# A change to a kernel

A Trainium2 kernel in raw Bass. Each change is traced through the code before it is run; then its result is given, and at the end why.

## The inputs

The reference program's inputs, by name, type and shape:

~~~text
L0_attn_x: float32 [4, 512, 128]
L0_attn_Wq: float32 [128, 128]
L0_attn_Wk: float32 [8, 128]
L0_attn_Wv: float32 [8, 128]
L0_attn_Wf: float32 [128, 128]
L0_attn_bf: float32 [128]
L0_ffn_gate_kernel: float32 [128, 16]
L0_ffn_gate_bias: float32 [16]
L0_ffn_w_gate: float32 [16, 128, 64]
L0_ffn_w_up: float32 [16, 128, 64]
L0_ffn_w_down: float32 [16, 64, 128]
L0_ffn_sw_gate: float32 [128, 128]
L0_ffn_sw_up: float32 [128, 128]
L0_ffn_sw_down: float32 [128, 128]
~~~

## The kernel

This version passes the check below. Parts that the changes do not touch are left out, as marked.

~~~python
from contextlib import ExitStack
import concourse.bass as bass
from concourse import mybir
ALU = mybir.AluOpType
ACT = mybir.ActivationFunctionType
AX = mybir.AxisListType
F32 = mybir.dt.float32
F32R = mybir.dt.float32r
BF16 = mybir.dt.bfloat16
P = 128
NB, SEQ, D = 4, 512, 128
NT = SEQ // P
E, M = 16, 64
CH = E * M // P + 1
NP2 = CH - 1
GROUPS, TOP_GROUPS, TOP_K, ROUTE_SCALE = 4, 2, 4, 2.5
HD, WINDOW = 8, 32
QB = 64
NBLK = SEQ // QB
EPS = 1e-5
UNITS = 2 * NB
LAG = 2
TICKS = NBLK + 3
CHUNK_TICKS = [0, 1, 2, 3, 5, 6, 7, 9, 10]
X_COLUMNS = {True: 4, False: 2}
LOGITS = {True: 4, False: 3}
XA_COLUMNS = {True: 8, False: 6}
Y_DONE = {True: 1, False: 0}
Y_ROWS = {True: 2, False: 1}
X_ADD = {True: 3, False: 1}
X_NORM = {True: 0, False: 0}
XA_NORM = {True: 4, False: 3}
DOWNS = {True: {3: (0,), 4: (1, 2), 5: (3,), 6: (4,), 7: (5,), 8: (6,)}, False: {e: (e - 2,) for e in range(2, CH)}}
HIDS = 5
ROUTE_STEPS = 23
ROUTE_ATTN = {5: (1, 1, 2), 6: (1, 1, 2), 7: (1, 1, 2), 8: (2, 2, 2), 9: (1, 1, 2), 10: (1, 0, 0)}
ROUTE_ALONE = {4: (1, 2, 2), 5: (1, 2, 2), 6: (1, 2, 2), 7: (1, 2, 2), 8: (1, 2, 0)}
PICKED = -1e30
ALONE = {0: 0, 1: 1, UNITS - 2: 2, UNITS - 1: 3}
def key_start(i):
    return min(max(QB * i - WINDOW, 0), SEQ - P)
def mask_kind(i):
    return 0 if i == 0 else 2 if i == NBLK - 1 else 1
def macaron(nc, x, wg, wu, wd, gk, gbias, wq, wk, wv, wf, ident_in, mask_in, sel_in, tri_in, beta_in, out):
    ctx = ExitStack()
    with ctx:
        def sb(name, shape, dt=F32):
            return ctx.enter_context(nc.sbuf_tensor(name, shape, dt))
        def ps(name, shape):
            return ctx.enter_context(nc.psum_tensor(name, shape, F32))
        def sem(name):
            return ctx.enter_context(nc.semaphore(name))
        X = sb("X", [P, UNITS, NT, D])
        wg_raw = sb("wg_raw", [P, CH * P])
        wu_raw = sb("wu_raw", [P, CH * P])
        wg_hi, wg_lo = sb("wg_hi", [P, CH * P], F32R), sb("wg_lo", [P, CH * P], F32R)
        wu_hi, wu_lo = sb("wu_hi", [P, CH * P], F32R), sb("wu_lo", [P, CH * P], F32R)
        wd_sb = sb("wd_sb", [P, CH, D])
        wd_hi, wd_lo = sb("wd_hi", [P, CH, D], F32R), sb("wd_lo", [P, CH, D], F32R)
        gk_raw = sb("gk_raw", [P, E])
        gk_parts = sb("gk_parts", [P, 2, E], F32R)
        gbias_sb = sb("gbias_sb", [P, E])
        wq_raw = sb("wq_raw", [P, D])
        wq_scaled = sb("wq_scaled", [P, D])
        wk_raw = sb("wk_raw", [P, HD])
        wv_raw = sb("wv_raw", [P, HD])
        wq_hi, wq_lo = sb("wq_hi", [P, 4, P], F32R), sb("wq_lo", [P, 4, P], F32R)
        wk_hi, wk_lo = sb("wk_hi", [P, P], F32R), sb("wk_lo", [P, P], F32R)
        wv_parts = sb("wv_parts", [P, 2, HD], F32R)
        v_lo = sb("v_lo", [P, NBLK, HD])
        wf_sb = sb("wf_sb", [P // 2 + 1, 2, D])
        ident = sb("ident", [P, P])
        ident_bf = sb("ident_bf", [P, P], BF16)
        mask_raw = sb("mask_raw", [P, 3, P])
        mask = sb("mask", [P, 3, P], BF16)
        sel_raw = sb("sel_raw", [P, NP2, P])
        sel = sb("sel", [P, NP2, P], F32R)
        tri = sb("tri", [P, GROUPS, GROUPS])
        beta = sb("beta", [P, 2])
        half = sb("half", [P, NT])
        eps = sb("eps", [P, NT])
        one = sb("one", [P, 1])
        pause = sb("pause", [P, 1])
        pool_pause = sb("pool_pause", [P, NT])
        stats = sb("stats", [P, NT, 6])
        mv = sb("mv", [P, NT, 2])
        amv = sb("amv", [P, NT, 2])
        var_eps = sb("var_eps", [P, NT])
        rstd = sb("rstd", [P, NT])
        x_centred = sb("x_centred", [P, NT, D])
        xn = sb("xn", [P, NT, D])
        xt_next_hi, xt_next_lo = sb("xt_next_hi", [P, SEQ], F32R), sb("xt_next_lo", [P, SEQ], F32R)
        xt_hi, xt_lo = sb("xt_hi", [P, SEQ], F32R), sb("xt_lo", [P, SEQ], F32R)
        xa_hi, xa_lo = sb("xa_hi", [P, SEQ], F32R), sb("xa_lo", [P, SEQ], F32R)
        r_exp = sb("r_exp", [P, NT, E])
        r_logit_lo = sb("r_logit_lo", [P, NT, E])
        r_logit = sb("r_logit", [P, NT, E])
        r_den = sb("r_den", [P, NT, E])
        r_score = sb("r_score", [P, NT, E])
        r_choice = sb("r_choice", [P, NT, E])
        r_pair = sb("r_pair", [P, NT * GROUPS, 6])
        r_group = sb("r_group", [P, NT, GROUPS])
        r_gt = sb("r_gt", [P, NT, GROUPS, GROUPS])
        r_eq = sb("r_eq", [P, NT, GROUPS, GROUPS])
        r_eq_tri = sb("r_eq_tri", [P, NT, GROUPS, GROUPS])
        r_before = sb("r_before", [P, NT, GROUPS, GROUPS])
        r_rank = sb("r_rank", [P, NT * GROUPS])
        r_masked = sb("r_masked", [P, NT, E + 8 - TOP_K])
        r_top8 = sb("r_top8", [P, NT, 8])
        r_left = sb("r_left", [P, NT, E + 8 - TOP_K])
        r_w = sb("r_w", [P, NT, E])
        r_sum = sb("r_sum", [P, NT])
        r_sum_eps = sb("r_sum_eps", [P, NT])
        r_inv = sb("r_inv", [P, NT])
        r_comb = sb("r_comb", [P, NT, E])
        comb = sb("comb", [P, NT, P])
        comb_t = sb("comb_t", [P, SEQ], F32R)
        th = sb("th", [P, 2, SEQ])
        sg = sb("sg", [P, 2, SEQ])
        gu = sb("gu", [P, 2, SEQ])
        c_sb = sb("c_sb", [P, 2, SEQ])
        hid = sb("hid", [P, HIDS, SEQ])
        hid_hi, hid_lo = sb("hid_hi", [P, HIDS, SEQ], F32R), sb("hid_lo", [P, HIDS, SEQ], F32R)
        y_sb = sb("y_sb", [P, SEQ])
        qk_hi = sb("qk_hi", [P, 2, SEQ], F32R)
        q_rep = sb("q_rep", [P, 2, NBLK, 2, QB], F32R)
        k_all = sb("k_all", [P, SEQ], F32R)
        k_diag = sb("k_diag", [P, 4, SEQ], F32R)
        v_one = sb("v_one", [P, NBLK, 32])
        neg_max = sb("neg_max", [P, 8])
        prob = sb("prob", [P, 2, 8, P])
        prob_t = sb("prob_t", [P, 2, 8, P])
        o_inv = sb("o_inv", [P, 8])
        o_norm = sb("o_norm", [P, 8, HD])
        o_raw = sb("o_raw", [P, 2 * P])
        o_t = sb("o_t", [P // 2 + 1, 2, SEQ])
        pG, pU, pA, pY = ps("pG", [P, SEQ]), ps("pU", [P, SEQ]), ps("pA", [P, SEQ]), ps("pY", [P, SEQ])
        pS0, pS1, pT, pO = ps("pS0", [P, SEQ]), ps("pS1", [P, SEQ]), ps("pT", [P, SEQ]), ps("pO", [P, SEQ])
        BACK = 2 * P
        qk_banks = [pS1, pT, pO, pS1, pS0]
        k_bank, v_bank = pS1, pT
        x_in = [sem(f"x_in{b}") for b in range(NB)]
# ... lines 143 to 147 left out
        first_centred = sem("first_centred")
        stats_done, mv_done, eps_done, rstd_done, centred_done, xn_done = (
            sem(n) for n in ("stats_done", "mv_done", "eps_done", "rstd_done", "centred_done", "xn_done"))
        astats_done, amv_done, aeps_done, arstd_done, acentred_done, axn_done = (
            sem(n) for n in ("astats_done", "amv_done", "aeps_done", "arstd_done", "acentred_done", "axn_done"))
        xt_psum, xt_hi_done, xt_lo_done = sem("xt_psum"), sem("xt_hi_done"), sem("xt_lo_done")
        xa_psum, xa_hi_done, xa_lo_done = sem("xa_psum"), sem("xa_hi_done"), sem("xa_lo_done")
        logits_psum, logits_lo_done, logits_done = sem("logits_psum"), sem("logits_lo_done"), sem("logits_done")
        gate_exp_done, route_step = sem("gate_exp_done"), sem("route_step")
# ... lines 157 to 172 left out
        WGP = 3
        WPC = CH * P // WGP
        def odd(u, attn, e):
            return not attn and (e % 2 == 1) != (u in (0, UNITS - 1))
        def g_bank(u, attn, e):
            return pS0 if odd(u, attn, e) else pG
        def u_bank(u, attn, e):
            return pS1 if odd(u, attn, e) else pU
        def c_bank(attn, e):
            return pT if not attn and e % 2 else pA
        def prep_bank(attn):
            return pA if attn else pO
        def wait(eng, s, per, index, k):
            n = index * per + k
            if not isinstance(n, int) or n > 0:
                eng.wait_ge(s, n)
        def wait_apart(eng, s, per, index, k):
            if isinstance(index, int):
                wait(eng, s, per, index, k)
            else:
                n = eng.snap(index * per + k)
                eng.wait_ge(zeroed, 9)
                eng.wait_ge(s, n)
        def schedule(attn):
            if attn:
                return [(t, CHUNK_TICKS.index(t) if t in CHUNK_TICKS else None) for t in range(TICKS)]
            return [(t, t) for t in range(CH)]
        def later_attention(u):
            return not isinstance(u, int) or LAG < u <= LAG + NB
        def downs_before(e):
            return e - HIDS + 1 if e >= HIDS else max(c + 1 for c in range(CH) if c % HIDS == e) - CH
        def after_alone(u):
            return isinstance(u, int) and u - 1 in ALONE
        def q_heads(w, c):
            h0 = 8 * (c % 2) + 4 * (c // 2)
            return w[:, HD * h0:HD * (h0 + 4)].rearrange("p (j d) -> p j d", d=HD).unsqueeze(2)\
                .to_broadcast([P, 4, 4, HD])
        def units(eng, unit):
            unit(0, False, False, False)
            unit(1, False, True, False)
            unit(2, True, True, False)
            with eng.Fori(3, 5) as u:
                unit(u, True, True, False)
            unit(5, True, False, False)
            unit(6, False, False, False)
            unit(7, False, False, True)
        block = ctx.enter_context(nc.Block())
        @block.sync
        def _(sp):
            x_t = x.rearrange("(u t p) d -> u p t d", p=P, t=NT)
            out_t = out.rearrange("(u t p) d -> u p t d", p=P, t=NT)
            sp.dma_start(X[:, 0], x_t[0]).then_inc(x_in[0], 16)
            sp.dma_start(ident[:], ident_in).then_inc(ident_loaded, 16)
            sp.dma_start(tri[:], tri_in).then_inc(const_in, 16)
            sp.dma_start(gk_raw[:], gk).then_inc(route_in, 16)
            sp.dma_start(gbias_sb[:], gbias).then_inc(route_in, 16)
            sp.dma_start(wg_raw[:], wg).then_inc(wg_in, 16)
            sp.dma_start(wu_raw[:], wu).then_inc(wu_in, 16)
            sp.dma_start(sel_raw[:], sel_in).then_inc(const_in, 16)
            sp.dma_start(wd_sb[:], wd).then_inc(wd_in, 16)
            for b in range(1, NB):
                sp.dma_start(X[:, b], x_t[b]).then_inc(x_in[b], 16)
            sp.dma_start(mask_raw[:], mask_in).then_inc(attn_w_in, 16)
            sp.dma_start(beta[:], beta_in).then_inc(attn_w_in, 16)
            sp.dma_start(wq_raw[:], wq).then_inc(attn_w_in, 16)
            sp.dma_start(wk_raw[:], wk).then_inc(attn_w_in, 16)
            sp.dma_start(wv_raw[:], wv).then_inc(attn_w_in, 16)
            sp.dma_start(wf_sb[:], wf).then_inc(attn_w_in, 16)
            for u in range(NB, UNITS - 1):
                sp.wait_ge(x_added, u + 1)
                sp.dma_start(out_t[u - NB], X[:, u]).then_inc(out_done, 16)
            for h in range(2):
                sp.wait_ge(x_added, UNITS + h)
                half_tiles = slice(h * NT // 2, (h + 1) * NT // 2)
                sp.dma_start(out_t[NB - 1][:, half_tiles], X[:, UNITS - 1, half_tiles]).then_inc(out_done, 16)
            sp.wait_ge(out_done, 16 * (NB + 1))
        @block.gpsimd
        def _(pool):
            pool.memset(half[:], -0.5).then_inc(zeroed, 1)
            pool.memset(eps[:], EPS).then_inc(zeroed, 1)
            pool.memset(one[:], 1.0).then_inc(zeroed, 1)
            pool.memset(r_masked[:], PICKED).then_inc(zeroed, 1)
            pool.memset(comb[:], 0.0).then_inc(zeroed, 1)
            def rstd_of(mv, mv_sem, eps_sem, rstd_sem, run):
                wait(pool, mv_sem, NT, run, NT)
                pool.tensor_tensor(var_eps[:], mv[:, :, 1], eps[:], ALU.add).then_inc(eps_sem, 1)
                wait(pool, eps_sem, 1, run, 1)
                pool.tensor_tensor(rstd[:], var_eps[:], half[:], ALU.pow).then_inc(rstd_sem, 1)
            pool.wait_ge(zeroed, 2)
            rstd_of(mv, mv_done, eps_done, rstd_done, 0)
            pool.memset(v_one[:], 0.0).then_inc(zeroed, 1)
            pool.memset(k_diag[:].bitcast(F32), 0.0).then_inc(zeroed, 1)
            pool.wait_ge(zeroed, 7)
            pool.memset(o_t[P // 2:P // 2 + 1, :, :], 1.0).then_inc(zeroed, 1)
            pool.wait_ge(zeroed, 8)
            pool.memset(v_one[:, :, HD:HD + 1], 1.0).then_inc(zeroed, 1)
            for n in range(1, WGP):
                cols = slice(n * WPC, (n + 1) * WPC)
                pool.wait_ge(w_hi_done, 2 + 2 * n)
                pool.tensor_tensor(wg_lo[:, cols], wg_raw[:, cols], wg_hi[:, cols].bitcast(F32), ALU.subtract)\
                    .then_inc(w_lo_late, 1)
                pool.wait_ge(w_hi_done, 3 + 2 * n)
                pool.tensor_tensor(wu_lo[:, cols], wu_raw[:, cols], wu_hi[:, cols].bitcast(F32), ALU.subtract)\
                    .then_inc(w_lo_late, 1)
            def normalize(slot, mv, centred_sem, xn_sem, rstd_sem, run, first_run):
                wait(pool, rstd_sem, 1, run, 1)
                pool.tensor_tensor(x_centred[:], X[:, slot], mv[:, :, 0:1].to_broadcast([P, NT, D]), ALU.subtract)\
                    .then_inc(centred_sem, 1)
                wait(pool, centred_sem, 1, run, 1 - first_run)
                pool.tensor_tensor(xn[:], x_centred[:], rstd[:].unsqueeze(2).to_broadcast([P, NT, D]), ALU.mult)\
                    .then_inc(xn_sem, 1)
            def unit(u, attn, next_attn, last):
                if isinstance(u, int) and u == LAG - 1:
                    pool.wait_ge(wd_hi_done, 1)
                    pool.tensor_tensor(wd_lo[:], wd_sb[:], wd_hi[:].bitcast(F32), ALU.subtract).then_inc(wd_lo_done, 1)
                for t, e in schedule(attn):
                    if t == X_NORM[attn] and not last:
                        rstd_of(mv, mv_done, eps_done, rstd_done, u + 1)
                        normalize(u + 1, mv, centred_done, xn_done, rstd_done, u + 1, 1)
                    if not attn and e < NP2:
                        wait(pool, gu_done, NP2, u, e + 1)
                        wait(pool, c_copied, NP2, ALONE[u], e + 1)
                        wait(pool, down_done, CH, u, downs_before(e))
                        pool.tensor_tensor(hid[:, e % HIDS, :], gu[:, e % 2, :], c_sb[:, e % 2, :], ALU.mult)\
                            .then_inc(hid_done, 1)
                    if not attn and e == CH - 1:
                        wait(pool, shared_done, 1, ALONE[u], 1)
                        pool.tensor_tensor(pool_pause[:], half[:], half[:], ALU.add).then_inc(hid_done, 1)
                    if attn and e is not None:
                        wait(pool, hid_done, CH, u, e + 1)
                        pool.tensor_tensor(hid_hi[:, e % HIDS, :], hid[:, e % HIDS, :],
                                           one[:].to_broadcast([P, SEQ]), ALU.mult).then_inc(hid_hi_done, 1)
                        wait(pool, hid_hi_done, CH, u - LAG, e + 1)
                        pool.tensor_tensor(hid_lo[:, e % HIDS, :], hid[:, e % HIDS, :],
                                           hid_hi[:, e % HIDS, :].bitcast(F32), ALU.subtract).then_inc(hid_lo_done, 1)
                    if t == XA_NORM[attn] and next_attn:
                        rstd_of(amv, amv_done, aeps_done, arstd_done, u - 1)
                        normalize(u - 1, amv, acentred_done, axn_done, arstd_done, u - 1, 0)
            units(pool, unit)
        @block.scalar
        def _(act):
            def next_x(run, bank):
                wait(act, xt_psum, 1, run, 1)
                act.activation(xt_next_hi[:], bank[:], ACT.Copy).then_inc(xt_hi_done, 1)
            def logits_lo(run, bank):
                wait(act, logits_psum, 1, run, 1)
                act.activation(r_logit_lo[:], bank[:, 0:NT * 2 * E].rearrange("p (t h e) -> p t h e", t=NT, h=2)
                               [:, :, 1, :], ACT.Copy).then_inc(logits_lo_done, 1)
            def gate_exp(run):
                wait(act, logits_done, 1, run, 1)
                act.activation(r_exp[:], r_logit[:], ACT.Exp, scale=-1.0).then_inc(gate_exp_done, 1)
            act.wait_ge(route_in, 32)
            act.activation(gk_parts[:, 0], gk_raw[:], ACT.Copy).then_inc(w_hi_done, 1)
            next_x(0, pO)
            def weights_hi(n):
                cols = slice(n * WPC, (n + 1) * WPC)
                act.wait_ge(wg_in, 16)
                act.activation(wg_hi[:, cols], wg_raw[:, cols], ACT.Copy).then_inc(w_hi_done, 1)
                act.wait_ge(wu_in, 16)
                act.activation(wu_hi[:, cols], wu_raw[:, cols], ACT.Copy).then_inc(w_hi_done, 1)
            def constants():
                act.wait_ge(wd_in, 16)
                act.activation(wd_hi[:], wd_sb[:], ACT.Copy).then_inc(wd_hi_done, 1)
                act.wait_ge(attn_w_in, 6 * 16)
                act.activation(ident_bf[:], ident[:], ACT.Copy).then_inc(consts_ready, 1)
                act.activation(mask[:], mask_raw[:], ACT.Copy).then_inc(consts_ready, 1)
                act.mul(wq_scaled[:], wq_raw[:], float(HD) ** -0.5).then_inc(wq_scaled_done, 1)
                act.wait_ge(wq_scaled_done, 1)
                for c in range(4):
                    act.activation(wq_hi[:, c, :].rearrange("p (j r d) -> p j r d", j=4, r=4), q_heads(wq_scaled, c),
                                   ACT.Copy).then_inc(attn_hi_done, 1)
                act.activation(wk_hi[:].rearrange("p (r d) -> p r d", d=HD),
                               wk_raw[:].unsqueeze(1).to_broadcast([P, P // HD, HD]), ACT.Copy).then_inc(attn_hi_done, 1)
                act.activation(wv_parts[:, 0], wv_raw[:], ACT.Copy).then_inc(attn_hi_done, 1)
            def move_x_hi(run):
                wait(act, xt_hi_done, 1, run, 1)
                wait(act, u_psum, CH, run, 0)
                act.activation(xt_hi[:], xt_next_hi[:].bitcast(F32), ACT.Copy).then_inc(xt_moved_hi, 1)
            weights_hi(0)
            move_x_hi(0)
            logits_lo(0, pO)
            gate_exp(0)
            weights_hi(1)
            weights_hi(2)
            def unit(u, attn, next_attn, last):
                a = u - LAG
                first = isinstance(u, int) and u == 0
                prep = prep_bank(attn)
                def tanh(e):
                    wait(act, g_psum, CH, u, e + 1)
                    wait(act, sg_done, CH, u, e - 1 if e else 0)
                    act.activation(th[:, e % 2], g_bank(u, attn, e)[:], ACT.Tanh, scale=0.5).then_inc(tanh_done, 1)
                def qk_high(n):
                    wait(act, qk_psum, 5, a, n + 1)
                    wait(act, qk_done, 5, a, max(n - 1, 0))
                    act.activation(qk_hi[:, n % 2, :], qk_banks[n][:], ACT.Copy).then_inc(qk_hi_done, 1)
                def copy_probs(i, h):
                    wait(act, t_psum, 2 * NBLK, a, 2 * i + h + 1)
                    wait(act, o_psum, NBLK, a, i - 1)
                    act.activation(prob_t[:, i % 2, 4 * h:4 * h + 4, :], pT[:].rearrange("p (s k) -> p s k", s=4),
                                   ACT.Copy).then_inc(t_copied, 1)
                def exps(i, h):
                    wait(act, max_done, 2 * NBLK, a, 2 * i + h + 1)
                    wait(act, t_psum, 2 * NBLK, a, 2 * i + h - 3)
                    for s in range(4 * h, 4 * h + 4):
                        ins = act.activation(prob[:, i % 2, s, :], (pS0, pS1)[h][:, P * (s % 4):P * (s % 4 + 1)],
                                             ACT.Exp, bias=neg_max[:, s:s + 1])
                    ins.then_inc(exp_done, 1)
                def combine_columns():
                    wait(act, comb_psum, 1, u, 1)
                    act.activation(comb_t[:], prep[:], ACT.Copy).then_inc(comb_t_done, 1)
                def copy_y():
                    wait(act, down_done, CH, u, 0)
                    act.activation(y_sb[:], pY[:], ACT.Copy).then_inc(y_copied, 1)
                def output_columns(b, i):
                    wait(act, ot_psum, NBLK, b, i + 1)
                    act.activation(o_t[0:P // 2, :, QB * i:QB * (i + 1)],
                                   pG[0:P // 2, 0:P].rearrange("p (c q) -> p c q", c=2),
                                   ACT.Copy).then_inc(ot_copied, 1)
                for t, e in schedule(attn):
# ... lines 393 to 414 left out
                    if t == X_COLUMNS[attn] and not last:
                        next_x(u + 1, prep)
                    if t == XA_COLUMNS[attn] and next_attn:
                        wait(act, xa_psum, 1, u - 1, 1)
                        act.activation(xa_hi[:], prep[:], ACT.Copy).then_inc(xa_hi_done, 1)
                    if not attn and e < NP2:
                        wait(act, c_psum, NP2, u, e + 1)
# ... lines 422 to 440 left out
                    if attn and 3 <= t < NBLK + 3:
                        wait(act, o_psum, NBLK, a, t - 2)
                        act.activation(o_raw[:], pO[:, 0:BACK], ACT.Copy).then_inc(o_copied, 1)
                    if attn and 4 <= t < NBLK + 3:
                        output_columns(a, t - 4)
# ... lines 446 to 451 left out
                    if t == LOGITS[attn] and not last:
                        logits_lo(u + 1, prep)
                    if attn and 3 <= t < NBLK + 2:
                        copy_probs(t - 2, 1)
# ... lines 456 to 465 left out
        def _(dve):
            def wait_by_memset(s, per, index, k):
                wait(dve, s, per, index, k)
                if not isinstance(index, int):
                    dve.memset(pause[:], 0.0)
            def layernorm(slot, sems, run):
                s_stats, s_mv, to = sems
                for t in range(NT):
                    dve.bn_stats(stats[:, t, :], X[:, slot, t, :]).then_inc(s_stats, 1)
                wait_by_memset(s_stats, NT, run, NT)
                for t in range(NT):
                    dve.bn_aggr(to[:, t, :], stats[:, t, :]).then_inc(s_mv, 1)
            F_LN = (stats_done, mv_done, mv)
            A_LN = (astats_done, amv_done, amv)
# ... lines 480 to 549 left out
            def route_part(run, attn, t, m):
                parts = [(tick, n, count) for tick, counts in (ROUTE_ATTN if attn else ROUTE_ALONE).items()
                         for n, count in enumerate(counts)]
                done = sum(count for tick, n, count in parts if (tick, n) < (t, m))
                here = sum(count for tick, n, count in parts if (tick, n) == (t, m))
                for k in range(done + 1, done + here + 1):
                    route(run, k)
            def next_x_lo(run, bank):
                wait(dve, xt_hi_done, 1, run, 1)
                dve.tensor_tensor(xt_next_lo[:], bank[:], xt_next_hi[:].bitcast(F32), ALU.subtract)\
                   .then_inc(xt_lo_done, 1)
            dve.wait_ge(x_in[0], 16)
# ... lines 562 to 564 left out
            dve.wait_ge(mv_done, NT)
            dve.tensor_tensor(x_centred[:], X[:, 0], mv[:, :, 0:1].to_broadcast([P, NT, D]), ALU.subtract)\
               .then_inc(first_centred, 1)
            dve.wait_ge(first_centred, 1)
            dve.wait_ge(rstd_done, 1)
            dve.tensor_tensor(xn[:], x_centred[:], rstd[:].unsqueeze(2).to_broadcast([P, NT, D]), ALU.mult)\
               .then_inc(xn_done, 1)
            next_x_lo(0, pO)
            def sum_logits(run, bank):
                wait(dve, logits_lo_done, 1, run, 1)
                dve.tensor_tensor(r_logit[:], bank[:, 0:NT * 2 * E].rearrange("p (t h e) -> p t h e", t=NT, h=2)
                                  [:, :, 0, :], r_logit_lo[:], ALU.add).then_inc(logits_done, 1)
            def move_x_lo(run):
                wait(dve, xt_lo_done, 1, run, 1)
                wait(dve, u_psum, CH, run, 0)
                dve.tensor_copy(xt_lo[:], xt_next_lo[:].bitcast(F32)).then_inc(xt_moved_lo, 1)
# ... lines 581 to 587 left out
            move_x_lo(0)
            sum_logits(0, pO)
            def unit(u, attn, next_attn, last):
                a = u - LAG
# ... lines 592 to 607 left out
                def q_part(c):
                    n = c if c < 3 else 4
                    wait(dve, qk_hi_done, 5, a, n + 1)
                    dve.scalar_tensor_tensor(q_rep[:, c // 2, :, c % 2, :],
                                             qk_hi[:, n % 2, :].bitcast(F32).rearrange("p (i q) -> p i q", q=QB),
                                             beta[:, 0:1], qk_banks[n][:].rearrange("p (i q) -> p i q", q=QB),
                                             ALU.mult, ALU.add).then_inc(qk_done, 1)
                def k_part():
                    wait(dve, qk_hi_done, 5, a, 4)
                    dve.scalar_tensor_tensor(k_all[:], qk_hi[:, 1, :].bitcast(F32), beta[:, 1:2], k_bank[:],
                                             ALU.mult, ALU.add).then_inc(qk_done, 1)
                    for j in (2, 3):
                        rows = slice(32 * j, 32 * j + 32)
                        wait(dve, qk_done, 5, a, 4)
                        dve.tensor_copy(k_diag[rows, j, :], k_all[rows, :].bitcast(F32)).then_inc(k_diag_done, 1)
                def chunk_gate(e):
                    wait(dve, tanh_done, CH, u, e + 1)
                    if e == 0 and after_alone(u):
                        dve.wait_ge(shared_done, ALONE[u - 1] + 1)
                    dve.scalar_tensor_tensor(sg[:, e % 2, :], th[:, e % 2], 1.0, g_bank(u, attn, e)[:], ALU.add, ALU.mult)\
                       .then_inc(sg_done, 1)
                def chunk_up(e):
                    wait(dve, sg_done, CH, u, e + 1)
                    wait(dve, u_psum, CH, u, e + 1)
                    up = u_bank(u, attn, e)
                    if e == CH - 1:
                        wait(dve, down_done, CH, u, downs_before(e))
                        dve.scalar_tensor_tensor(hid[:, e % HIDS, :], sg[:, e % 2, :], 0.5, up[:], ALU.mult, ALU.mult)\
                           .then_inc(hid_done if attn else shared_done, 1)
                    else:
                        wait(dve, hid_done, CH, u, e - 1)
                        dve.scalar_tensor_tensor(gu[:, e % 2, :], sg[:, e % 2, :], 0.5, up[:], ALU.mult, ALU.mult)\
                           .then_inc(gu_done, 1)
                def chunk_weight(e):
                    if e == 0 and isinstance(u, int):
                        wait(dve, hid_done, CH, u, 0)
                    wait(dve, gu_done, NP2, u, e + 1)
                    wait(dve, c_psum, NP2, u, e + 1)
                    wait(dve, down_done, CH, u, downs_before(e))
                    dve.tensor_tensor(hid[:, e % HIDS, :], gu[:, e % 2, :], c_bank(attn, e)[:], ALU.mult)\
                       .then_inc(hid_done, 1)
                def negated_max(i, h):
                    wait(dve, s_psum, 2 * NBLK, a, 2 * i + h + 1)
                    wait(dve, exp_done, 2 * NBLK, a, 2 * i + h - 1)
                    dve.tensor_reduce(neg_max[:, 4 * h:4 * h + 4], (pS0, pS1)[h][:].rearrange("p (s k) -> p s k", s=4),
                                      AX.X, ALU.max, negate=True).then_inc(max_done, 1)
                def add_output():
                    wait(dve, y_back, 1, u, 0)
                    dve.scalar_tensor_tensor(X[:, u - 1].rearrange("p t d -> p (t d)"), pO[:], 0.5,
                                             X[:, u - 1].rearrange("p t d -> p (t d)"), ALU.mult, ALU.add)\
                       .then_inc(x_added, 1)
                def next_layernorm():
                    if isinstance(u, int) and u + 1 < NB:
                        dve.wait_ge(x_in[u + 1], 16)
                    else:
                        wait_apart(dve, attn_added, 1, u, 2 - NB)
                    layernorm(u + 1, F_LN, u + 1)
                first = isinstance(u, int) and u == 0
                prep = prep_bank(attn)
                for t, e in schedule(attn):
                    if attn and t == 0:
# ... lines 669 to 705 left out
                    if t == X_COLUMNS[attn] and not last:
                        next_x_lo(u + 1, prep)
                    if t == XA_COLUMNS[attn] and next_attn:
                        wait(dve, xa_hi_done, 1, u - 1, 1)
                        dve.tensor_tensor(xa_lo[:], prep[:], xa_hi[:].bitcast(F32), ALU.subtract)\
                           .then_inc(xa_lo_done, 1)
                    if attn and 2 <= t < NBLK + 1:
                        negated_max(t - 1, 1)
                    if not last:
                        route_part(u + 1, attn, t, 1)
                    if attn and t == 0:
                        q_part(3)
                        wait(dve, v_lo_done, 1, a, 1)
                        wait(dve, o_psum, NBLK, a, 0)
                        dve.tensor_tensor(v_one[:, :, 0:HD], v_bank[:, 0:NBLK * 2 * HD]
                                          .rearrange("p (i h d) -> p i h d", h=2, d=HD)[:, :, 0, :], v_lo[:],
                                          ALU.add).then_inc(v_done, 1)
                    if attn and e is not None and e < NP2:
                        chunk_weight(e)
                    if not attn and t == X_ADD[attn] and not first:
                        add_output()
                    o_all = pO[:, BACK:2 * BACK].rearrange("p (s r) -> p s r", r=32)
                    if attn and 3 <= t < NBLK + 3:
                        wait(dve, back_psum, NBLK, a, t - 2)
                        dve.reciprocal(o_inv[:], o_all[:, :, HD]).then_inc(o_inv_done, 1)
                    if not last:
                        route_part(u + 1, attn, t, 2)
                    if attn and 3 <= t < NBLK + 3:
                        wait(dve, o_inv_done, NBLK, a, t - 2)
                        wait(dve, ot_psum, NBLK, a, t - 3)
                        dve.tensor_tensor(o_norm[:], o_all[:, :, 0:HD], o_inv[:].unsqueeze(2)
                                          .to_broadcast([P, 8, HD]), ALU.mult).then_inc(o_norm_done, 1)
                    if t == LOGITS[attn] and not last:
                        sum_logits(u + 1, prep)
                    if isinstance(u, int) and u == 1 and e == 2:
                        attention_weights_lo()
                    if t == X_NORM[attn] and first:
                        next_layernorm()
                    if t == XA_NORM[attn] and next_attn:
                        wait_apart(dve, x_added, 1, u, 0)
                        layernorm(u - 1, A_LN, u - 1)
            units(dve, unit)
            for h in range(2):
                tiles = X[:, UNITS - 1, h * NT // 2:(h + 1) * NT // 2].rearrange("p t d -> p (t d)")
                dve.wait_ge(y_back, UNITS + h)
                dve.scalar_tensor_tensor(tiles, (pO, pT)[h][:, 0:SEQ // 2], 0.5, tiles, ALU.mult, ALU.add)\
                   .then_inc(x_added, 1)
        @block.tensor
        def _(pe):
            def three(dst, w_hi, w_lo, x_hi, x_lo, start=True):
                pe.matmul(dst, w_hi, x_hi, start=start, stop=False)
                pe.matmul(dst, w_lo, x_hi, start=False, stop=False)
                return pe.matmul(dst, w_hi, x_lo, start=False, stop=True)
            def to_columns(bank, done, xn_sem, run):
                wait(pe, xn_sem, 1, run, 1)
                for t in range(NT):
                    ins = pe.transpose(bank[:, P * t:P * (t + 1)], xn[:, t, :], ident[:])
                ins.then_inc(done, 1)
            def logits(run, bank):
                wait(pe, xt_hi_done, 1, run, 1)
                wait(pe, xt_lo_done, 1, run, 1)
                for t in range(NT):
                    tok = slice(P * t, P * (t + 1))
                    dst = bank[:, 2 * E * t:2 * E * (t + 1)]
                    parts = gk_parts[:].rearrange("p h e -> p (h e)")
                    pe.matmul(dst, xt_next_hi[:, tok], parts, start=True, stop=False)
                    ins = pe.matmul(dst, xt_next_lo[:, tok], parts, start=False, stop=True)
                ins.then_inc(logits_psum, 1)
            def down(n, e, split, first_unit=False):
                if split:
                    wait(pe, hid_lo_done, CH, n - LAG, e + 1)
                else:
                    wait(pe, hid_done, CH, n, e + 1)
                if e == 0:
                    wait(pe, y_copied, 1, n, 0)
                if first_unit and e == 0:
                    pe.wait_ge(wd_in, 16)
                start, stop = e == 0, e == CH - 1
                if split:
                    pe.matmul(pY[:], wd_hi[:, e, :], hid_hi[:, e % HIDS, :], start=start, stop=False)
                    pe.matmul(pY[:], wd_lo[:, e, :], hid_hi[:, e % HIDS, :], start=False, stop=False)
                    pe.matmul(pY[:], wd_hi[:, e, :], hid_lo[:, e % HIDS, :], start=False, stop=stop)\
                      .then_inc(down_done, 1)
                else:
                    pe.matmul(pY[:], wd_sb[:, e, :], hid[:, e % HIDS, :], start=start, stop=stop).then_inc(down_done, 1)
            def y_to_rows(n, bank):
                wait(pe, y_copied, 1, n, 1)
                wait(pe, x_added, 1, n, 0)
                for s in range(NT):
                    ins = pe.transpose(bank[:, P * s:P * (s + 1)], y_sb[:, P * s:P * (s + 1)], ident[:])
                ins.then_inc(y_back, 1)
            pe.wait_ge(zeroed, 5)
            for _ in range(3):
                pe.matmul(pY[:], comb[:, 0, :], comb[:].rearrange("p t k -> p (t k)"), start=True, stop=True)
            pe.wait_ge(ident_loaded, 16)
            to_columns(pO, xt_psum, xn_done, 0)
            pe.wait_ge(w_hi_done, 1)
            pe.wait_ge(w_lo_done, 1)
            logits(0, pO)
            def unit(u, attn, next_attn, last):
                a = u - LAG
                first = isinstance(u, int) and u == 0
                prep = prep_bank(attn)
                def gate(t, e):
                    if attn and t >= 5:
                        wait(pe, ot_copied, NBLK, a, t - 4)
                    if e == 0:
                        wait(pe, xt_moved_hi, 1, u, 1)
                        wait(pe, xt_moved_lo, 1, u, 1)
                        if after_alone(u) and not attn:
                            wait(pe, sg_done, CH, u, -1)
                            wait(pe, gu_done, NP2, u, 0)
                        elif after_alone(u):
                            wait(pe, sg_done, CH, u, 0)
                            pe.wait_ge(shared_done, ALONE[u - 1] + 1)
                        else:
                            wait(pe, sg_done, CH, u, 0)
                            wait(pe, hid_done, CH, u, 0)
                    if e == 1 and after_alone(u) and not attn:
                        wait(pe, sg_done, CH, u, 0)
                        pe.wait_ge(shared_done, ALONE[u - 1] + 1)
                    if first:
                        n = (P * (e + 1) - 1) // WPC
                        pe.wait_ge(*((w_lo_late, 2 * n) if n else (w_lo_done, 3)))
                    if e == 1 and isinstance(u, int) and u == LAG + NB:
                        pe.wait_ge(attn_added, NB)
                    cols = slice(P * e, P * (e + 1))
                    before = e if attn else e - 1
                    if e > 0:
                        wait(pe, sg_done, CH, u, before)
                    three(g_bank(u, attn, e)[:], wg_hi[:, cols], wg_lo[:, cols], xt_hi[:], xt_lo[:]).then_inc(g_psum, 1)
                def up(e):
                    cols = slice(P * e, P * (e + 1))
                    if e > 0:
                        wait(pe, gu_done, NP2, u, e if attn else e - 1)
                    three(u_bank(u, attn, e)[:], wu_hi[:, cols], wu_lo[:, cols], xt_hi[:], xt_lo[:]).then_inc(u_psum, 1)
                def combine(e):
                    if e == 0:
                        wait(pe, comb_t_done, 1, u, 1)
                        if first:
                            pe.wait_ge(consts_ready, 1)
                    elif attn:
                        wait(pe, hid_done, CH, u, e)
                        if e == CHUNK_TICKS.index(LOGITS[attn] + 1):
                            wait(pe, logits_done, 1, u + 1, 1)
                        if e == CHUNK_TICKS.index(XA_COLUMNS[attn] + 1) and next_attn:
                            wait(pe, xa_lo_done, 1, u - 1, 1)
                    else:
                        wait(pe, c_copied, NP2, ALONE[u], e - 1)
                    pe.matmul(c_bank(attn, e)[:], sel[:, e, :], comb_t[:], start=True, stop=True).then_inc(c_psum, 1)
                def combine_to_columns():
                    wait(pe, route_step, ROUTE_STEPS, u, ROUTE_STEPS)
                    if attn:
                        wait(pe, hid_done, CH, u, -1)
                    for s in range(NT):
                        ins = pe.transpose(prep[:, P * s:P * (s + 1)], comb[:, s, :], ident[:])
                    ins.then_inc(comb_psum, 1)
                def columns(t):
                    if t == X_COLUMNS[attn] and not last:
                        if attn:
                            wait(pe, hid_done, CH, u, t)
                        else:
                            wait(pe, comb_t_done, 1, u, 1)
                            wait(pe, x_added, 1, u, 0)
                        to_columns(prep, xt_psum, xn_done, u + 1)
                    if t == XA_COLUMNS[attn] and next_attn:
                        if attn:
                            wait(pe, hid_done, CH, u, t - 1)
                        wait(pe, logits_done, 1, u + 1, 1)
                        to_columns(prep, xa_psum, axn_done, u - 1)
                def transpose_probs(i, h):
                    wait(pe, exp_done, 2 * NBLK, a, 2 * i + h + 1)
                    wait(pe, t_copied, 2 * NBLK, a, 2 * i + h)
                    if i == 0 and h == 0:
                        wait(pe, v_done, 1, a, 1)
                    for s in range(4):
                        ins = pe.transpose(pT[:, P * s:P * (s + 1)], prob[:, i % 2, 4 * h + s, :], ident[:])
                    ins.then_inc(t_psum, 1)
                def weighted_values(i):
                    wait(pe, t_copied, 2 * NBLK, a, 2 * i + 2)
                    wait(pe, o_norm_done, NBLK, a, i)
                    if i == 0:
                        wait(pe, x_added, 1, u, 0)
                    for j in range(4):
                        ins = pe.matmul(pO[32 * j:32 * j + 32, 0:BACK], v_one[:, i, :],
                                        prob_t[:, i % 2].rearrange("p (h j) q -> p j h q", h=2)[:, j, :, :],
                                        start=True, stop=True)
                    ins.then_inc(o_psum, 1)
                def gate_bank_free(b, i, gates):
                    wait(pe, sg_done, CH, u, gates)
                    wait(pe, ot_copied, NBLK, b, i)
                def output_to_rows(i):
                    wait(pe, o_copied, NBLK, a, i + 1)
                    for h in range(2):
                        ins = pe.transpose(pO[:, BACK + P * h:BACK + P * (h + 1)], o_raw[:, P * h:P * (h + 1)],
                                           ident[:])
                    ins.then_inc(back_psum, 1)
                def output_to_columns(b, i):
                    wait_apart(pe, o_norm_done, NBLK, b, i + 1)
                    pe.transpose(pG[0:P // 2, 0:P], o_norm[:].rearrange("p s d -> p (s d)"), ident[:])\
                      .then_inc(ot_psum, 1)
                def scores(i, h):
                    if i == 0 and h == 0:
                        wait(pe, qk_done, 5, a, 5)
                        wait(pe, k_diag_done, 4, a, 4)
                    ks = key_start(i)
                    bank = (pS0, pS1)[h]
                    wait(pe, exp_done, 2 * NBLK, a, 2 * i + h - 1)
                    pe.matmul(bank[:], ident_bf[:], mask[:, mask_kind(i):mask_kind(i) + 1, :]
                              .to_broadcast([P, 4, P]), start=True, stop=False)
                    pe.matmul(bank[:], q_rep[:, h, i, :, :].rearrange("p c q -> p (c q)"),
                              k_diag[:, :, ks:ks + P], start=False, stop=True).then_inc(s_psum, 1)
                def project():
                    wait(pe, ot_copied, NBLK, a, 0)
                    wait(pe, exp_done, 2 * NBLK, a, 0)
                    for s in range(NT):
                        tok = slice(P * s, P * (s + 1))
                        dst = pS0[:, P * s:P * (s + 1)]
                        pe.matmul(dst, o_t[:, 0, tok], wf_sb[:, 0, :], start=True, stop=False)
                        ins = pe.matmul(dst, o_t[:, 1, tok], wf_sb[:, 1, :], start=False, stop=True)
                    ins.then_inc(attn_psum, 1)
                for t, e in schedule(attn):
# ... lines 928 to 977 left out
                    if first and e == 0:
                        for _ in range(3):
                            pe.matmul(pY[:], wg_raw[:, 0:P], wg_raw[:, 0:SEQ], start=True, stop=True)
                        combine_to_columns()
                    if attn and 1 <= t < NBLK + 1:
# ... lines 983 to 987 left out
                    if attn and t == 0:
# ... lines 989 to 992 left out
                        for i in range(NBLK):
                            keys = slice(key_start(i), key_start(i) + P)
                            dst = v_bank[:, 2 * HD * i:2 * HD * (i + 1)]
                            parts = wv_parts[:].rearrange("p h d -> p (h d)")
                            pe.matmul(dst, xa_hi[:, keys], parts, start=True, stop=False)
                            ins = pe.matmul(dst, xa_lo[:, keys], parts, start=False, stop=True)
                        ins.then_inc(v_psum, 1)
                    if t == Y_ROWS[attn] and not first:
                        if not attn:
                            wait(pe, comb_t_done, 1, u, 1)
                        y_to_rows(u - 1, pO)
                    if e is not None and e < NP2:
                        combine(e)
                    if attn and 4 <= t < NBLK + 2:
                        output_to_columns(a, t - 4)
                    if t == Y_DONE[attn] and not first:
                        down(u - 1, CH - 1, later_attention(u))
                    for c in DOWNS[attn].get(t, ()):
                        down(u, c, attn, first)
                    if attn and 3 <= t < NBLK + 3:
# ... lines 1013 to 1017 left out
                    if t == LOGITS[attn] and not last:
                        logits(u + 1, prep)
                    if attn and 2 <= t < NBLK + 2:
                        transpose_probs(t - 2, 1)
# ... lines 1022 to 1025 left out
            for h in range(2):
                pe.wait_ge(y_copied, UNITS + h)
                for t in range(NT // 2):
                    cols = slice(h * SEQ // 2 + P * t, h * SEQ // 2 + P * (t + 1))
                    ins = pe.transpose((pO, pT)[h][:, P * t:P * (t + 1)], y_sb[:, cols], ident[:])
                ins.then_inc(y_back, 1)
def kernel(**inputs):
# ... lines 1033 to 1035 left out
    def a(name):
        return np.asarray(inputs[name])
    def put(z):
        return np.ascontiguousarray(z)
# ... lines 1040 to 1062 left out
    args = [nc.dram_tensor(n, z.shape, mybir.dt.from_np(z.dtype), kind="ExternalInput").ap()
            for n, z in arrays.items()]
    out = nc.dram_tensor("out", (NB * SEQ, D), F32, kind="ExternalOutput").ap()
# ... lines 1066 to 1069 left out
~~~

## The check

Each version is built for the chip and then run in the instruction-level simulator with its race detector on. The run must end, and the outputs must be finite and agree with the reference within bounds. A version can fail by a data race, a semaphore race, a deadlock, NaN or inf, wrong values, a read of memory that it has not written, or a refusal by the build. The simulator fills memory that was never written with NaN and refuses most reads of bytes that still belong to an earlier tile.

## Change 1, to the kernel above

~~~diff
--- before.py
+++ after.py
@@ -29,11 +29,11 @@
 Y_ROWS = {True: 2, False: 1}
 X_ADD = {True: 3, False: 1}
 X_NORM = {True: 0, False: 0}
-XA_NORM = {True: 4, False: 3}
-DOWNS = {True: {3: (0,), 4: (1, 2), 5: (3,), 6: (4,), 7: (5,), 8: (6,)}, False: {e: (e - 2,) for e in range(2, CH)}}
+XA_NORM = {True: 3, False: 3}
+DOWNS = {True: {3: (0,), 4: (1, 2), 5: (3,), 6: (4,), 8: (5,), 10: (6,)}, False: {e: (e - 2,) for e in range(2, CH)}}
 HIDS = 5
 ROUTE_STEPS = 23
-ROUTE_ATTN = {5: (1, 1, 2), 6: (1, 1, 2), 7: (1, 1, 2), 8: (2, 2, 2), 9: (1, 1, 2), 10: (1, 0, 0)}
+ROUTE_ATTN = {5: (1, 2, 2), 6: (1, 2, 2), 7: (1, 2, 1), 8: (2, 2, 2), 9: (1, 1, 1), 10: (0, 0, 0)}
 ROUTE_ALONE = {4: (1, 2, 2), 5: (1, 2, 2), 6: (1, 2, 2), 7: (1, 2, 2), 8: (1, 2, 0)}
 PICKED = -1e30
 ALONE = {0: 0, 1: 1, UNITS - 2: 2, UNITS - 1: 3}
~~~

### Trace

1. The diff, in order:
- `XA_NORM[True]` goes from 4 to 3. It places `layernorm(u - 1, A_LN, ...)` on DVE (stats, amv) and `rstd_of(amv...)` plus `normalize(u - 1, ...)` on pool (var_eps, rstd, x_centred, xn).
- `DOWNS[True]` moves down 5 from tick 7 to 8 and down 6 from tick 8 to 10 (pY, down_done, hid_hi/hid_lo slots).
- `ROUTE_ATTN` redistributes the DVE route steps.

2. Route counts. Old: 4+4+4+6+4+1 = 23. New: 5+5+4+6+3+0 = 23 = `ROUTE_STEPS`. `route_part` emits k consecutively, so every step appears once and in order. The first step is still at (5, 0), after `sum_logits` at tick 4. Steps finish at tick 9 instead of 10. The body of `route` is left out, but its relative order is unchanged. No fault is visible here.

3. Does a later down starve the ring? `HIDS` = 5. `chunk_weight(5)` at tick 6 needs down_done 9u+1 (tick 3); chunk 6 at tick 7 needs +2 and chunk 7 at tick 9 needs +3 (tick 4). Chunk 8 at tick 10 needs +4 (tick 5). For the next unit, `downs_before(0)` = 6-9 = -3, meaning 6 downs of this unit; `downs_before(1)` = -2 means 7. PE issues down 5 at tick 8 and down 6 at tick 10, both inside `TICKS` = 11. Down 5 waits hid_lo_done for chunk 5 (tick 6), down 6 for chunk 6 (tick 7). The ascending order 0..6 holds, so start/stop flags on pY stay right. Where down 7 is issued is not printed, but `Y_DONE` puts down 8 at tick 1 of the next unit. This closes on the printed counts.

4. Does the pool stream change? At t=3, e=3: pool waits `hid_done` 9u+4, writes hid_hi and hid_lo slot 3. The XA block comes last in the tick. Tick 4 has e=None and no other pool work. The pool instruction order is therefore identical before and after; only the time of its input `amv_done` moves.

5. DVE stream. Formerly tick 4 ran `next_x_lo(u + 1, prep)` (X_COLUMNS[True] = 4) and, at its end, the A_LN layernorm. Now the layernorm stands at the end of tick 3, before `next_x_lo`. Its data: `wait_apart(dve, x_added, 1, u, 0)` is met by `add_output` at tick 3, earlier in the same tick, fed by `y_to_rows` at PE tick 2. X[:, u-1] is complete, and no deadlock arises.

6. Who else holds xn? Pool writes xn for u+1 at tick 0 (`xn_done`). PE reads it in `to_columns(prep, xt_psum, xn_done, u + 1)` at t=4. Pool overwrites it with the normalized X[:, u-1] in the XA block. Does anything hold that overwrite until the transposes have read? Waits in the pool block are `amv_done`, `aeps_done`, `arstd_done`, `acentred_done`; none is xt_psum.

7. In the earlier version the chain was: transposes -> xt_psum -> `next_x` on act -> xt_hi_done -> DVE `next_x_lo` wait -> layernorm -> amv_done -> pool. With the layernorm ahead of `next_x_lo`, that chain is gone.

8. Another chain is sought, with u=2. PE waits `hid_done` 9·2+4 = 22 before the transposes; this comes from `chunk_weight(3)` at DVE tick 3. Pool also waits hid_done 22. Both sides start from the same event. After chunk_weight(3), DVE waits back_psum 1, o_inv_done 1 and ot_psum 0 before the layernorm; back_psum 1 comes from `output_to_rows(0)` at PE tick 3, ahead of the tick-4 transposes. Some DVE lines of the tick are left out, but they precede chunk_weight(3), whose increment the transposes themselves need, so they cannot wait for those transposes. Nothing orders the read.

9. Result at u=2: amv_done reaches its count from tick-3 work, pool computes rstd and x_centred and writes xn, while PE's four transposes read xn with no semaphore between them. Separate engines are ordered only by semaphores, as the Trainium skill states in its architecture overview. Units 3 and 4 repeat it. Unit 1 uses `XA_NORM[False]` = 3 after X_COLUMNS[False] = 2, so it keeps its chain.

10. Other shared buffers: var_eps, rstd and x_centred have unchanged pool order, with tick-0 results consumed on pool. amv of the previous unit was consumed before that unit's `xa_lo` on DVE. These do not add a fault.

11. Weighing: the downs and route hunks hold. The write-after-read on xn lacks an ordering on every schedule in units 2 to 4. PE probably reads first in time, so values may even be right, and the race detector is forecast to report it first.

Verdict before the run: it fails with a data race (chance of passing: 4 in 100).

### Result

The version failed with a data race.

~~~text
RaceCondition: Single-core race (core 0)
WRITE(xn) without proper synchronization with prior op READ(xn) which is PE instruction #307, but this WRITE is only synchronized with PE instructions through #300.
Prior Instruction I-3670 :  PE Matmult wait:S[xn_done]>=4 out=[dt.float32@pA_set:[[512, 128], [1, 128]]] in=[dt.float32@ident_set:[[128, 128], [1, 128]], dt.float32@xn_set:[[512, 128], [1, 128]]] start_tensor_calc=True stop_tensor_calc=True is_transpose=True tile_size=(128, 128) tile_position=(0, 0) 
Current Instruction I-227 :  PL TensorTensor wait:S[acentred_done]>=2 out=[dt.float32@xn_set:[[512, 128], [1, 512]]] in=[dt.float32@x_centred_set:[[512, 128], [1, 512]], dt.float32@rstd_set:[[4, 128], [1, 4], [0, 128]]] op=AluOpType.mult  update:S[axn_done]++1
~~~

## Trying a fix

Steps 6 to 9 found this at unit 2: PE's read waits xn_done>=4, the pool write waits acentred_done>=2, and pool is synchronized only through PE #300, not #307. Pool needs the lost xt_psum order; a wait before `rstd_of(amv, ...)` supplies it and keeps the earlier layernorm.

~~~diff
--- before.py
+++ after.py
@@ -307,4 +307,6 @@
                                            hid_hi[:, e % HIDS, :].bitcast(F32), ALU.subtract).then_inc(hid_lo_done, 1)
                     if t == XA_NORM[attn] and next_attn:
+                        if attn:
+                            wait(pool, xt_psum, 1, u + 1, 1)
                         rstd_of(amv, amv_done, aeps_done, arstd_done, u - 1)
                         normalize(u - 1, amv, acentred_done, axn_done, arstd_done, u - 1, 0)
~~~

At unit 2 the wait asks for xt_psum 4, raised by the last transpose that reads xn. Those transposes need hid_done 22 and xn_done 4, both available before the pool wait, and downs 0 to 2 need chunks pool has already split, so no cycle shows. Later increments come from PE in order. The risk is in left-out lines: where down 7 stands, and whether a moved route step or down lost an ordering too. Chance of passing: 85 in 100.

The patched version passed the check.

The run confirms that the wait on `xt_psum` cures the race in the simulator, with the new down and route schedules kept, though neither was tested alone; the patched version was not run on a chip. Only the write of `xn` needs this order, so the patch also holds `var_eps`, `rstd` and `x_centred`, and gives up their overlap with the transposes. By the printed code the wait could stand before the multiply in `normalize`; that placement was not run.

## Why change 1 failed

The deciding rule, from the message, is that a write must be synchronized with earlier reads of the same memory. Before the change the DVE order, `next_x_lo` ahead of the layernorm, carried that through `amv_done`. The Trainium skill's architecture overview calls unsynced access to the same memory a real hazard, so a chip could overwrite `xn` before PE reads it; whether timing would expose this is not run.

The trace in hindsight. The forecast before the change was right. Steps 6 to 8 decided it, and they hold: the missing hold on `xn`, the lost chain through `next_x_lo`, and the common start at `hid_done` 22. Recounts agree: the route steps sum to 23, and `downs_before` for chunks 0 and 1 gives -3 and -2.

Some statements rest on left-out lines, among them that `add_output` runs at tick 3 of an attention unit (step 5; the printed call is under `not attn`), and that `output_to_rows(0)` stands at PE tick 3 (step 8). Step 3 puts down 8 at tick 1 of the next unit; that holds after units 2 to 4, but unit 6 is not an attention unit, so after unit 5 `Y_DONE[False]` puts it at tick 0. Step 11's "PE probably reads first" was a guess; the message does show the read as the prior operation in this run. The patched version keeps the new down and route schedules and passes, so the simulator found no fault in them together; the run does not show where the left-out calls stand.

To carry over. When a layernorm or similar producer is moved earlier on one engine, list the waits it used to follow. Check whether any of them was the only thing keeping a downstream engine from overwriting a shared buffer before its reader finished.
